# A change to a kernel

A Trainium2 kernel in raw Bass. Each change is traced through the code before it is run; then its result is given, and at the end why.

## The inputs

The reference program's inputs, by name, type and shape:

~~~text
x: float32 [32, 64, 256]
ctx_1024: float32 [32, 64, 128]
fside_BxSx2_0: float32 [32, 64, 2]
L0_xattn_Wq: float32 [256, 256]
L0_xattn_Wkv: float32 [128, 512]
L0_xattn_Wout: float32 [256, 256]
L0_xattn_bout: float32 [256]
L0_ffn_gamma: float32 [256]
L0_ffn_beta: float32 [256]
L0_ffn_mu: float32 [256, 16, 128]
L0_ffn_scale: float32 [1]
L0_ffn_W1: float32 [16, 256, 64]
L0_ffn_b1: float32 [16, 64]
L0_ffn_W2: float32 [16, 64, 256]
L0_ffn_b2: float32 [16, 256]
~~~

## The kernel

This version passes the check below. Parts that the changes do not touch are left out, as marked.

~~~python
import concourse.bass as bass
from concourse import mybir
from contextlib import ExitStack
F32 = mybir.dt.float32
F32R = mybir.dt.float32r
ALU = mybir.AluOpType
ACT = mybir.ActivationFunctionType
AX = mybir.AxisListType
P = 128
BATCH, SEQ, DIM, CDIM = 32, 64, 256, 128
TILES = BATCH * SEQ // P
KD = DIM // P
HEADS, HD = 32, 8
EXPERTS, SLOTS, HID = 16, 128, 64
ES = EXPERTS * SLOTS
AHEAD = 4
BANK = 512
LN_EPS = 1e-5
L2_EPS = 1e-12
ROPE_FREQ = (1.0, 0.01)
SAFE = 80.0
GROUPS = 4
HC = HID + 1
VC = HD + 1
VBUF = 3
NQ = 4
LATE = 5
def wait(eng, sem, value):
    if isinstance(value, int) and value <= 0:
        return
    eng.wait_ge(sem, value)
def build(nc, x, ctx_in, pos, Wq, Wkv, Wout, bout, gamma, beta, mu, scale, W1, b1, W2, b2, out):
    ctx = ExitStack()
    with ctx:
        def sb(name, *shape, dt=F32):
            return ctx.enter_context(nc.sbuf_tensor(name, list(shape), dt))
        def split(name, *shape):
            return sb(name + "_h", *shape, dt=F32R), sb(name + "_l", *shape, dt=F32R)
        def sem(name):
            return ctx.enter_context(nc.semaphore(name))
        ident = sb("ident", P, P)
        ones = sb("ones", P, P)
        wqkv = split("wqkv", P, KD + 2, DIM)
# ... lines 44 to 61 left out
        hmask = sb("hmask", P, 4)
        hmask_g = sb("hmask_g", P, 16)
        xa = sb("xa", P, TILES, DIM)
        ctile = sb("ctile", P, TILES, CDIM)
        st1 = sb("st1", P, TILES, 6)
        ln1 = sb("ln1", P, 8, TILES)
        xl = sb("xl", P, 2, DIM)
        xn = sb("xn", P, 2, DIM)
        xT = split("xT", P, 3, P)
        ra = sb("ra", P, 64, 8)
        rb = sb("rb", P, 64, 8)
        qkr = sb("qkr", P, 2, DIM)
        qT = sb("qT", P, 2, P)
        kT = sb("kT", P, 2, 4, P)
# ... lines 76 to 94 left out
        bank = [ctx.enter_context(nc.psum_tensor(f"bank{i}", [P, BANK], F32)) for i in range(8)]
# ... lines 96 to 100 left out
        mu_loaded = sem("mu_loaded")
        w12_loaded = sem("w12_loaded")
        wb_loaded = sem("wb_loaded")
        ctx_loaded = [sem("ctx_loaded0"), sem("ctx_loaded1")]
        bout_loaded = sem("bout_loaded")
        ident_step = sem("ident_step")
        consts_pool = sem("consts_pool")
# ... lines 108 to 114 left out
        muss_clamped = sem("muss_clamped")
# ... lines 116 to 118 left out
        rb_ready = sem("rb_ready")
# ... lines 120 to 134 left out
        xT_filled = sem("xT_filled")
        xT_split = sem("xT_split")
        xT_ready = sem("xT_ready")
        qk_filled = sem("qk_filled")
        v_filled = sem("v_filled")
        ropeab_done = sem("ropeab_done")
        qk_roped = sem("qk_roped")
        v_ready = sem("v_ready")
        q_filled = sem("q_filled")
        k_filled = sem("k_filled")
        q_ready = sem("q_ready")
        k0_ready = sem("k0_ready")
        k1_ready = sem("k1_ready")
# ... lines 148 to 153 left out
        pT_ready = sem("pT_ready")
# ... lines 155 to 158 left out
        oT_ready = sem("oT_ready")
        a_filled = sem("a_filled")
        x1_ready = sem("x1_ready")
# ... lines 162 to 200 left out
        ctx_d = ctx_in.rearrange("b s d -> (b s) d").rearrange("(t p) d -> p t d", p=P)
        pos_d = pos.rearrange("b s c -> (b s) c").rearrange("(t p) c -> p t c", p=P)
        out_d = out.rearrange("b s d -> (b s) d").rearrange("(t p) d -> p t d", p=P)
        def row(v, n):
            return v.rearrange("(a d) -> a d", a=1).broadcast_to([P, n])
        PER = BANK // (2 * HC)
        HG = [range(i, min(i + PER, EXPERTS)) for i in range(0, EXPERTS, PER)]
        GG = [(HG[i][0], HG[min(i + 1, len(HG) - 1)][-1] + 1) for i in range(0, len(HG), 2)]
        LB = (0, 1, 2, 5)
        HB = (4, 5, 3)
        def flat(t):
            return t[:].rearrange("p a b -> p (a b)")
        wqkv_raw = flat(pT)[:, 0:(KD + 2) * DIM].rearrange("p (k n) -> p k n", n=DIM)
        w1_raw, w2_raw = w12_raw[:, 0, :], w12_raw[:, 1, :]
        musq = [flat(eb), w12_raw[:, 0, :]]
        mu_rb = flat(eb)
# ... lines 217 to 221 left out
        XW = EXPERTS * 2 * HC
# ... lines 223 to 226 left out
        block = ctx.enter_context(nc.Block())
        @block.sync
        def _(sp):
            def load_ctx(i):
                n = TILES // 2
                sp.dma_start(ctile[:, n * i:n * i + n, :], ctx_d[:, n * i:n * i + n, :]).then_inc(ctx_loaded[i], 16)
            def store(t, p):
                sp.wait_ge(yo_ready, t + 1)
                sp.dma_start(out_d[:, t, :], yo[:, p, :]).then_inc(stored[p], 16)
            sp.dma_start(xa[:, 0:AHEAD, :], x_d[:, 0:AHEAD, :]).then_inc(x_loaded[0], 16)
            load_ctx(0)
            sp.dma_start(wqkv_raw[:, 0:KD, :], Wq.rearrange("(k p) n -> p k n", p=P)).then_inc(wqkv_loaded, 16)
            sp.dma_start(wqkv_raw[:, KD:KD + 2, :], Wkv.rearrange("p (k n) -> p k n", k=2)).then_inc(wqkv_loaded, 16)
            sp.dma_start(posb[:], pos_d).then_inc(pos_loaded, 16)
            sp.dma_start(xa[:, AHEAD:TILES, :], x_d[:, AHEAD:TILES, :]).then_inc(x_loaded[1], 16)
            sp.dma_start(scaleb[:], row(scale, 1)).then_inc(small_loaded, 16)
            sp.dma_start(boutb[:], row(bout, DIM)).then_inc(bout_loaded, 16)
            load_ctx(1)
            for k in range(KD):
                sp.dma_start(w1_raw[:, k * 1024:(k + 1) * 1024].rearrange("p (e h) -> p e h", h=HID),
                             W1[:, k * P:(k + 1) * P, :].rearrange("e p h -> p e h")).then_inc(w12_loaded, 16)
            sp.dma_start(w2_raw.rearrange("p (k d) -> p k d", d=DIM),
                         W2.rearrange("e h d -> (e h) d").rearrange("(k p) d -> p k d", p=P)).then_inc(w12_loaded, 16)
            sp.dma_start(wo[:], Wout.rearrange("(k p) n -> p k n", p=P)).then_inc(wo_loaded, 16)
            sp.dma_start(mu_raw[:], mu.rearrange("(k p) e s -> p k (e s)", p=P)).then_inc(mu_loaded, 16)
            sp.wait_ge(mu_ready, NQ * KD)
            sp.dma_start(b1b.rearrange("p e h -> p (e h)"), row(b1.rearrange("e h -> (e h)"), EXPERTS * HID))\
                .then_inc(wb_loaded, 16)
            sp.dma_start(b2s[:], b2).then_inc(wb_loaded, 16)
            sp.dma_start(gammab, row(gamma, DIM)).then_inc(wb_loaded, 16)
            sp.dma_start(betab, row(beta, DIM)).then_inc(wb_loaded, 16)
            with sp.Fori(0, TILES // 2) as i:
                for p in range(2):
                    store(i * 2 + p, p)
            for p in range(2):
                sp.wait_ge(stored[p], 16 * TILES // 2)
        @block.gpsimd
        def _(pool):
            g = nc.gpsimd
            g.memset(ident[:], 0.0).then_inc(ident_step, 1)
            pool.wait_ge(ident_step, 1)
            g.affine_select(out=ident[:], in_=ident[:], compare_op=ALU.not_equal, fill=1.0, base=0,
# ... lines 269 to 273 left out
            def rsqrt(a, r, tmp, step, base):
                n = r.shape[1]
                g.tensor_tensor(tmp[0], a, mhalf[:, 0:n], ALU.pow).then_inc(step, 1)
                g.tensor_tensor(tmp[2], a, mhalf[:, 0:n], ALU.mult).then_inc(step, 1)
                pool.wait_ge(step, base + 1)
                g.tensor_tensor(tmp[1], tmp[0], tmp[0], ALU.mult).then_inc(step, 1)
                pool.wait_ge(step, base + 3)
                g.tensor_tensor(tmp[1], tmp[1], tmp[2], ALU.mult).then_inc(step, 1)
                pool.wait_ge(step, base + 4)
                g.tensor_tensor(tmp[1], tmp[1], threehalf[:, 0:n], ALU.add).then_inc(step, 1)
                pool.wait_ge(step, base + 5)
                return g.tensor_tensor(r, tmp[0], tmp[1], ALU.mult)
            def norm_x(t):
                wait(pool, xT_filled, t - 1)
                g.tensor_scalar(xn[:, t % 2, :], xa[:, t, :], ln1[:, 4, t].unsqueeze(1), ln1[:, 6, t].unsqueeze(1),
                                ALU.subtract, ALU.mult).then_inc(xn_ready, 1)
                if t == 0:
                    pool.wait_ge(bout_loaded, 16)
                g.tensor_tensor(xa[:, t, :], xa[:, t, :], boutb[:], ALU.add).then_inc(xb_ready, 1)
            def rope_sums(t):
                pool.wait_ge(ropeab_done, t * 2 + 2)
                wait(pool, q_filled, t)
                for e in range(2):
                    g.tensor_tensor(qkr[:].rearrange("p a (n e) -> p (a n) e", e=2)[:, :, e],
                                    ra[:].rearrange("p h (c e) -> p (h c) e", e=2)[:, :, e],
                                    rb[:].rearrange("p h (c e) -> p (h c) e", e=2)[:, :, 1 - e],
                                    ALU.add).then_inc(qk_roped, 1)
            def deviations(L, t0, t1, step, base, done):
                rsqrt(L[:, 5, t0:t1], L[:, 6, t0:t1], (L[:, 1, t0:t1], L[:, 3, t0:t1], L[:, 7, t0:t1]), step, base)\
                    .then_inc(done, 1)
            def split_pool(raw, halves, base, done):
                high, low = halves
                g.tensor_copy(high, raw).then_inc(split_step, 1)
                pool.wait_ge(split_step, base + 1)
                g.tensor_tensor(low, raw, high.bitcast(F32), ALU.subtract).then_inc(done, 1)
            def split_w(j):
                raw, halves, c = (w1_raw, w1, j) if j < NQ else (w2_raw, w2, j - NQ)
                if j == 0:
                    pool.wait_ge(w12_loaded, 48)
                cols = slice(c * BANK, (c + 1) * BANK)
                split_pool(raw[:, cols], [flat(h)[:, cols] for h in halves], j, w12_ready)
            def square_mu(c):
                if c == 0:
                    pool.wait_ge(mu_loaded, 16)
                cols = slice(c * BANK, (c + 1) * BANK)
                for k in range(KD):
                    g.tensor_tensor(musq[k][:, cols], mu_raw[:, k, cols], mu_raw[:, k, cols], ALU.mult)\
                        .then_inc(musq_ready, 1)
                pool.wait_ge(musq_ready, c * 3 + 2)
                g.tensor_tensor(musq[0][:, cols], musq[0][:, cols], musq[1][:, cols], ALU.add).then_inc(musq_ready, 1)
            def mu_norms():
                pool.wait_ge(muss_clamped, NQ)
                R = [mu_r[:, i, :] for i in range(5)]
                rsqrt(R[0], R[1], (R[2], R[3], R[4]), mur_step, 0).then_inc(mur_ready, 1)
            def clear_xw():
                g.memset(w12f[:, 0:XW], 0.0).then_inc(xw_step, 1)
                pool.wait_ge(xw_step, 1)
                for b in range(2):
                    g.memset(xw[64 * b:64 * b + 64, :, b * HC + HID:b * HC + HC], 1.0).then_inc(xw_const, 1)
                pool.wait_ge(xw_const, 2)
            def scale_mu(c, k):
                if k == 0:
                    pool.wait_ge(rb_ready, c + 1)
                cols, n = slice(c * BANK, (c + 1) * BANK), c * KD + k
                g.tensor_tensor(mu_raw[:, k, cols], mu_raw[:, k, cols], mu_rb[:, cols], ALU.mult)\
                    .then_inc(muscale_step, 1)
                pool.wait_ge(muscale_step, n + 1)
                split_pool(mu_raw[:, k, cols], [h[:, k, cols] for h in mun], 2 * NQ + n, mu_ready)
            def step(s, *work):
                if s + 1 < TILES:
                    rope_sums(s + 1)
                if s + 3 < TILES:
                    norm_x(s + 3)
                for what, at in work:
                    what(*at)
# ... lines 349 to 373 left out
            def affine(t, p):
                pool.wait_ge(z_ready, t + 1)
                g.tensor_tensor(xl[:, p, :], xl[:, p, :], gammab, ALU.mult).then_inc(aff_step, 1)
                pool.wait_ge(aff_step, t + 1)
                g.tensor_tensor(xl[:, p, :], xl[:, p, :], betab, ALU.add).then_inc(xl_ready, 1)
            def row_scale(t, p):
                s = sm2[:, p, :]
                pool.wait_ge(ss_clamped, t + 1)
                rsqrt(s[:, 0:1], s[:, 3:4], (s[:, 1:2], s[:, 2:3], s[:, 4:5]), rn_step, t * 6).then_inc(rn_step, 1)
                pool.wait_ge(rn_step, t * 6 + 6)
                wait(pool, e_ready, (t - 1) * 4)
                g.tensor_tensor(rn[:, p:p + 1], s[:, 3:4], scaleb[:], ALU.mult).then_inc(rn_ready, 1)
# ... lines 386 to 402 left out
        def _(act):
            a = nc.scalar
            act.wait_ge(wqkv_loaded, 32)
            a.copy(flat(wqkv[0]), flat(wqkv_raw)).then_inc(wqkv_step, 1)
            act.wait_ge(ang_ready, 1)
            a.activation(ang[:], ang[:], ACT.Sin).then_inc(sin_ready, 1)
            def exp_group(t, gr):
                act.wait_ge(sub_done, t * 4 + gr + 1)
                g = pb[:, t % 2, gr].rearrange("p h k -> p (h k)")
                a.activation(g, g, ACT.Exp, scale=HD ** -0.5).then_inc(p_ready, 1)
            def pT_copy(t, gr):
                act.wait_ge(pT_filled, t * 4 + gr + 1)
                if gr == 0:
                    wait(act, o_filled, t)
                a.copy(pT[:, 4 * gr:4 * gr + 4, :].rearrange("p a b -> p (a b)"), bank[6 + gr % 2][:])\
                    .then_inc(pT_ready, 1)
            def v_copy(t):
                act.wait_ge(v_filled, t + 1)
                wait(act, o_filled, t - VBUF + 1)
                for b in range(2):
                    for j in range(2):
                        src = bank[6][64 * b:64 * b + 64, 0:DIM].rearrange(
                            "p (n j d) -> p n j d", j=2, d=HD)[:, :, j, :]
                        a.copy(vw[64 * j:64 * j + 64, t % VBUF, b, :, j * VC:j * VC + HD], src).then_inc(v_ready, 1)
            def q_copy(t):
                act.wait_ge(q_filled, t + 1)
                wait(act, s_filled, t * 4)
                a.copy(qT[:], bank[6][:, DIM:2 * DIM].rearrange("p (j n) -> p j n", j=2)).then_inc(q_ready, 1)
            def k1_copy(t):
                for j in range(4):
                    a.activation(kT[:, 1, j, :], bank[7][:, 3 * P:4 * P], ACT.Copy, scale=hmask[:, j:j + 1])\
                        .then_inc(k1_ready, 1)
            def oT_copy(t, b=5):
                act.wait_ge(onT_filled, t + 1)
                a.copy(oT[:], bank[b][:, 0:DIM]).then_inc(oT_ready, 1)
            def xT_high(t):
                act.wait_ge(xT_filled, t + 1)
                a.copy(flat(xT[0]), bank[7][:, 0:3 * P]).then_inc(xT_split, 1)
            def rb_copy(c):
                act.wait_ge(rb_filled, c + 1)
                a.copy(mu_rb[:, c * BANK:(c + 1) * BANK], bank[7][:]).then_inc(rb_ready, 1)
            def step(s, norms=None):
                if s >= 1:
                    pT_copy(s - 1, 3)
                if s + 1 < TILES:
                    v_copy(s + 1)
                else:
                    act.wait_ge(w12_ready, 2 * NQ)
                    sumsq(0, 0)
                exp_group(s, 0)
                if s + 2 < TILES:
                    xT_high(s + 2)
                exp_group(s, 1)
                if norms is not None:
                    rb_copy(norms)
                if s + 1 < TILES:
                    q_copy(s + 1)
                    k1_copy(s + 1)
                pT_copy(s, 0)
                exp_group(s, 2)
                pT_copy(s, 1)
                if s >= 1:
                    oT_copy(s - 1)
                exp_group(s, 3)
                pT_copy(s, 2)
            def sumsq(t, p):
                act.wait_ge(xl_ready, t + 1)
                a.activation(sq, xl[:, p, :], ACT.Square, accum_out=ss[:, p:p + 1]).then_inc(ss_ready, 1)
            def slot_exps(t, p, chunks=range(4)):
                if 0 in chunks:
                    act.wait_ge(rn_ready, t + 1)
                    wait(act, es_ready, t)
                for c in chunks:
                    act.wait_ge(l_filled, t * 4 + c + 1)
                    a.activation(eb[:, 4 * c:4 * c + 4, :].rearrange("p a b -> p (a b)"), bank[LB[c]][:], ACT.Exp,
                                 scale=rn[:, p:p + 1], bias=nshift[:]).then_inc(e_ready, 1)
            def eT_copy(t, groups):
                for gr in groups:
                    act.wait_ge(eT_filled, t * 4 + gr + 1)
                    a.copy(eT[:, 4 * gr:4 * gr + 4, :].rearrange("p a b -> p (a b)"),
                           bank[(6, 7, 0, 1)[gr]][:]).then_inc(eT_act, 1)
            def gelus(t):
                for i, (e0, e1) in enumerate(GG):
                    act.wait_ge(hn_ready, t * len(HG) + min(2 * i + 2, len(HG)))
                    a.activation(hb[:, e0:e1], hb[:, e0:e1], ACT.Gelu).then_inc(h_ready, 1)
            def gT_high(t):
                for c in range(2):
                    act.wait_ge(g_filled, t * 2 + c + 1)
                    a.copy(gT[0][:, 4 * c:4 * c + 4, :].rearrange("p a b -> p (a b)"), bank[(6, 3)[c]][:])\
                        .then_inc(gT_split, 1)
            def ffn_step(s, p, last=False, sums=True):
                eT_copy(s, range(4) if last else (0, 2))
                gelus(s)
                if not last:
                    slot_exps(s + 1, 1 - p)
                gT_high(s)
                if sums:
                    sumsq(s + 2, p)
# ... lines 501 to 521 left out
        def _(dve):
# ... lines 523 to 528 left out
            def moments(st, L, t0, t1, var_scale, var_bias, step, base, done):
                L = [L[:, i, t0:t1] for i in range(8)]
# ... lines 531 to 537 left out
                dve.wait_ge(step, base + 5)
                v.tensor_scalar(L[3], L[3], DIM / 4.0, None, ALU.mult).then_inc(step, 1)
                dve.wait_ge(step, base + 6)
                v.tensor_tensor(L[2], L[2], L[3], ALU.add).then_inc(step, 1)
# ... lines 542 to 548 left out
            PI = 3.141592653589793
            PI32 = 3.1415925
            TURN_HI, ROUND = 6.28125, 12582912.0
            TURN_LO = 2 * PI - TURN_HI
            dve.wait_ge(pos_loaded, 16)
            for f in range(2):
                v.tensor_scalar(ang[:, 1, :, :, f], posb[:], ROPE_FREQ[f], None, ALU.mult).then_inc(ang_step, 1)
            dve.wait_ge(ang_step, 2)
            v.tensor_scalar(ang[:, 0], ang[:, 1], PI / 2, None, ALU.add).then_inc(ang_step, 1)
            dve.wait_ge(ang_step, 3)
            v.tensor_scalar(turns[:], ang[:], 1 / (2 * PI), ROUND, ALU.mult, ALU.add).then_inc(ang_step, 1)
            dve.wait_ge(ang_step, 4)
            v.tensor_scalar(turns[:], turns[:], ROUND, None, ALU.subtract).then_inc(ang_step, 1)
            dve.wait_ge(ang_step, 5)
            af, tf = (z[:].rearrange("p a t c f -> p (a t c f)") for z in (ang, turns))
# ... lines 564 to 568 left out
            dve.wait_ge(ang_step, 7)
            v.tensor_scalar(af, af, PI32, -PI32, ALU.min, ALU.max).then_inc(ang_ready, 1)
            def xT_low(t):
                dve.wait_ge(xT_split, t + 1)
                v.tensor_tensor(flat(xT[1]), bank[7][:, 0:3 * P], flat(xT[0]).bitcast(F32), ALU.subtract)\
                    .then_inc(xT_ready, 1)
            def rope_products(t):
                dve.wait_ge(qk_filled, t + 1)
                src = bank[4][:].rearrange("p (h c) -> p h c", c=8)
                v.tensor_tensor(ra[:], src, cosb[:, t, :].unsqueeze(1).broadcast_to([P, 64, 8]), ALU.mult)\
                    .then_inc(ropeab_done, 1)
                v.tensor_tensor(rb[:], src, sinb[:, t, :].unsqueeze(1).broadcast_to([P, 64, 8]), ALU.mult)\
                    .then_inc(ropeab_done, 1)
            def k_copy(t):
                dve.wait_ge(k_filled, t + 1)
                wait(dve, oT_ready, t - 1)
                v.tensor_tensor(kT[:, 0], bank[5][:, DIM:DIM + P].unsqueeze(1).broadcast_to([P, 4, P]),
                                hmask[:].unsqueeze(2).broadcast_to([P, 4, P]), ALU.mult).then_inc(k0_ready, 1)
            def softmax_max(t, gr):
                dve.wait_ge(s_filled, t * 4 + gr + 1)
                v.reduce_max(mx[:, gr, :], bank[gr][:].rearrange("p (h k) -> p h k", k=SEQ), AX.X)\
                    .then_inc(max_done, 1)
            def softmax_sub(t, gr):
                dve.wait_ge(max_done, t * 4 + gr + 1)
                v.tensor_tensor(pb[:, t % 2, gr], bank[gr][:].rearrange("p (h k) -> p h k", k=SEQ),
                                mx[:, gr, :].unsqueeze(2).broadcast_to([P, 8, SEQ]), ALU.subtract)\
                    .then_inc(sub_done, 1)
            def normalise(t):
                dve.wait_ge(o_filled, t + 1)
                o = bank[4][:, 0:HEADS * VC].rearrange("p (h c) -> p h c", c=VC)
                v.reciprocal(rc[:], o[:, :, HD]).then_inc(rc_done, 1)
                dve.wait_ge(rc_done, t + 1)
                v.tensor_tensor(on[:].rearrange("p (h d) -> p h d", d=HD), o[:, :, 0:HD],
                                rc[:].unsqueeze(2).broadcast_to([P, HEADS, HD]), ALU.mult).then_inc(on_ready, 1)
            def residual(t, b=5):
                dve.wait_ge(a_filled, t + 1)
                dve.wait_ge(xb_ready, t + 1)
                v.tensor_tensor(xa[:, t, :], bank[b][:, 0:DIM], xa[:, t, :], ALU.add).then_inc(x1_ready, 1)
            def stats(t):
                dve.wait_ge(x1_ready, t + 1)
                v.bn_stats(st2[:, t, :], xa[:, t, :]).then_inc(st2_ready, 1)
            def mu_clamp(q):
                dve.wait_ge(muss_ready, q + 1)
                v.tensor_scalar(mu_r[:, 0, 4 * q:4 * q + 4], bank[7][:, 3 * P:3 * P + 4], L2_EPS * L2_EPS, None, ALU.max)\
                    .then_inc(muss_clamped, 1)
            def step(s, norms=None):
                if s + 1 < TILES:
                    rope_products(s + 1)
                softmax_max(s, 0)
                softmax_sub(s, 0)
                if s + 1 == TILES:
                    xlT_copy(0, 6)
                    clamp(0, 0)
                if s >= 2:
                    residual(s - 2)
                softmax_max(s, 1)
                softmax_sub(s, 1)
                if s + 2 < TILES:
                    xT_low(s + 2)
                if norms is not None:
                    mu_clamp(norms)
                softmax_max(s, 2)
                softmax_sub(s, 2)
                if s >= 1:
                    normalise(s - 1)
                softmax_max(s, 3)
                softmax_sub(s, 3)
                if s + 1 < TILES:
                    k_copy(s + 1)
                if s >= 2:
                    stats(s - 2)
            def center(t, p):
                wait(dve, xlT_filled, t - 1)
                v.tensor_scalar(xl[:, p, :], xa[:, t, :], ln2[:, 4, t].unsqueeze(1), ln2[:, 6, t].unsqueeze(1),
                                ALU.subtract, ALU.mult).then_inc(z_ready, 1)
            def clamp(t, p):
                dve.wait_ge(ss_ready, t + 1)
                wait(dve, rn_ready, t - 1)
                v.tensor_scalar(sm2[:, p, 0:1], ss[:, p:p + 1], L2_EPS * L2_EPS, None, ALU.max)\
                    .then_inc(ss_clamped, 1)
            def xlT_copy(t, b=2):
                dve.wait_ge(xlT_filled, t + 1)
                v.tensor_copy(flat(xlT[0]), bank[b][:, 0:DIM]).then_inc(xlT_split, 1)
                dve.wait_ge(xlT_split, t + 1)
                v.tensor_tensor(flat(xlT[1]), bank[b][:, 0:DIM], flat(xlT[0]).bitcast(F32), ALU.subtract)\
                    .then_inc(xlT_ready, 1)
# ... lines 655 to 659 left out
            for e in range(2):
# ... lines 661 to 664 left out
                v.tensor_scalar(dst.rearrange("p t c f -> p (t c) f"), ang[:, 1].rearrange("p t c f -> p (t c) f"),
                                1.0 - 2.0 * e, None, ALU.mult).then_inc(rope_ready, 1)
            dve.wait_ge(x_loaded[1], 16)
            for t in range(AHEAD, AHEAD + 6):
# ... lines 669 to 701 left out
            def xw_copy(t):
                for c in range(2):
                    dve.wait_ge(xw_filled, t * 2 + c + 1)
                    for b in range(2):
                        rows = slice(64 * b, 64 * b + 64)
                        v.tensor_tensor(xw[rows, 8 * c:8 * c + 8, b * HC:b * HC + HID],
                                        bank[2 + c][rows].rearrange("p (e h) -> p e h", h=HID),
                                        b1b[rows, 8 * c:8 * c + 8, :], ALU.add).then_inc(xw_ready, 1)
            def eT_copy(t, gr):
                dve.wait_ge(eT_filled, t * 4 + gr + 1)
                v.tensor_copy(eT[:, 4 * gr:4 * gr + 4, :].rearrange("p a b -> p (a b)"), bank[(6, 7, 0, 1)[gr]][:])\
                    .then_inc(eT_dve, 1)
            def sums(t, p):
                wait(dve, esT_filled, t)
                dve.wait_ge(e_ready, t * 4 + 4)
                v.reduce_sum(es[:], eb[:], AX.X).then_inc(es_ready, 1)
                dve.wait_ge(es_ready, t + 1)
                v.reduce_sum(rs[:, p, 0:1], es[:], AX.X).then_inc(rs_step, 1)
                dve.wait_ge(rs_step, t * 2 + 1)
                v.reciprocal(rs[:, p, 1:2], rs[:, p, 0:1]).then_inc(rs_step, 1)
            def hidden(t, last):
                for i, gr in enumerate(HG):
                    if i == 3 and not last:
                        eT_copy(t, 3)
                    n, e0 = len(gr), gr[0]
                    dve.wait_ge(h_filled, t * len(HG) + i + 1)
                    src = bank[HB[i % 3]][:, 0:n * 2 * HC].rearrange("p (n b c) -> p n b c", b=2, c=HC)
                    v.reciprocal(rh[:, e0:e0 + n, :], src[:, :, :, HID]).then_inc(rh_done, 1)
                    dve.wait_ge(rh_done, t * len(HG) + i + 1)
                    v.tensor_tensor(hb[:, e0:e0 + n], src[:, :, :, 0:HID],
                                    rh[:, e0:e0 + n, :].unsqueeze(3).broadcast_to([P, n, 2, HID]),
                                    ALU.mult).then_inc(hn_ready, 1)
            def gT_low(t):
                dve.wait_ge(esT_filled, t + 1)
                v.tensor_copy(esT[:], bank[7][0:EXPERTS, 0:P]).then_inc(esT_ready, 1)
                for c in range(2):
                    high, low = (h[:, 4 * c:4 * c + 4, :].rearrange("p a b -> p (a b)") for h in gT)
                    dve.wait_ge(gT_split, t * 2 + c + 1)
                    v.tensor_tensor(low, bank[(6, 3)[c]][:], high.bitcast(F32), ALU.subtract).then_inc(gT_ready, 1)
            def finish(t, p):
                dve.wait_ge(y_filled, t + 1)
                dve.wait_ge(rs_step, t * 2 + 2)
                if not isinstance(t, int) or t >= 2:
                    dve.wait_ge(stored[p], (t - p) * 8)
                v.scalar_tensor_tensor(out=yo[:, p, :], in0=bank[4][:, 0:DIM], scalar=rs[:, p, 1:2], in1=xa[:, t, :],
                                       op0=ALU.mult, op1=ALU.add).then_inc(yo_ready, 1)
# ... lines 748 to 781 left out
        def _(pe):
            mm = nc.tensor.matmul
            pe.wait_ge(consts_pool, 4)
            def mm3(o, a, b, first=True, last=True):
                mm(o, a[1], b[0], start=first, stop=False)
                mm(o, a[0], b[1], start=False, stop=False)
                return mm(o, a[0], b[0], start=False, stop=last)
            def transpose_x(t):
                pe.wait_ge(xn_ready, t + 1)
                pe.wait_ge(ctx_loaded[t // 8], 16)
                if t == 1:
                    pe.wait_ge(xT_ready, 1)
                wait(pe, pT_ready, (t - 2) * 4)
                for k in range(KD):
                    nc.tensor.transpose(bank[7][:, k * P:(k + 1) * P], xn[:, t % 2, k * P:(k + 1) * P], ident[:])
                nc.tensor.transpose(bank[7][:, 2 * P:3 * P], ctile[:, t, :], ident[:]).then_inc(xT_filled, 1)
            def project_qk(t):
                pe.wait_ge(xT_ready, t + 1)
                if t <= 2:
                    wait(pe, ropeab_done, t * 2)
                wait(pe, on_ready, t - 2)
                for k in range(KD):
                    mm3(bank[4][:, 0:DIM], [h[:, k, :] for h in xT], [h[:, k, :] for h in wqkv],
                        first=(k == 0), last=(k == KD - 1))
                mm3(bank[4][:, DIM:2 * DIM], [h[:, KD, :] for h in xT], [h[:, KD, :] for h in wqkv])\
                    .then_inc(qk_filled, 1)
            def project_v(t):
                wait(pe, pT_ready, (t - 1) * 4 - 1)
                if t == 1:
                    pe.wait_ge(v_ready, 4)
                mm3(bank[6][:, 0:DIM], [h[:, KD, :] for h in xT], [h[:, KD + 1, :] for h in wqkv])\
                    .then_inc(v_filled, 1)
            def transpose_kq(t):
                pe.wait_ge(qk_roped, t * 2 + 2)
                wait(pe, x1_ready, t - 2)
                if t == 1:
                    pe.wait_ge(k0_ready, 1)
                nc.tensor.transpose(bank[5][:, DIM:DIM + P], qkr[:, 1, 0:P], ident[:]).then_inc(k_filled, 1)
                pe.wait_ge(v_ready, t * 4 + 4)
                for j in range(2):
                    nc.tensor.transpose(bank[6][:, (2 + j) * P:(3 + j) * P], qkr[:, 0, j * P:(j + 1) * P], ident[:])
                pe.wait_ge(xT_ready, min(t + 2, TILES))
                if 4 <= t < 4 + NQ:
                    pe.wait_ge(muss_clamped, t - 3)
                if 9 <= t < 9 + NQ:
                    pe.wait_ge(rb_ready, t - 8)
                nc.tensor.transpose(bank[7][:, 3 * P:4 * P], qkr[:, 1, P:2 * P], ident[:]).then_inc(q_filled, 1)
            def logits(t):
                pe.wait_ge(q_ready, t + 1)
                pe.wait_ge(k0_ready, t + 1)
                pe.wait_ge(k1_ready, t * 4 + 4)
                wait(pe, sub_done, t * 4)
                for half in range(2):
                    for b in range(2):
                        for g in range(GROUPS):
                            rows, cols = slice(32 * g, 32 * g + 32), slice(64 * b, 64 * b + 64)
                            m = mm(bank[g][cols, 256 * half:256 * half + 256].rearrange("p (j n) -> p j n", j=4),
                                   qT[rows, half, cols], kT[rows, half, :, cols], start=True, stop=True)
                            if half and b:
                                m.then_inc(s_filled, 1)
            def transpose_p(t, gr):
                pe.wait_ge(p_ready, t * 4 + gr + 1)
                if gr == 0:
                    pe.wait_ge(q_ready, min(t + 2, TILES))
                    if t + 1 == TILES:
                        pe.wait_ge(xlT_ready, 1)
                if gr == 1:
                    pe.wait_ge(xT_ready, min(t + 3, TILES))
                    pe.wait_ge(k1_ready, min(t + 2, TILES) * 4)
                if gr >= 2:
                    pe.wait_ge(pT_ready, t * 4 + gr - 1)
                for i in range(4):
                    m = nc.tensor.transpose(bank[6 + gr % 2][:, i * P:(i + 1) * P],
                                            pb[:, t % 2, gr, 2 * i:2 * i + 2, :].rearrange("p h k -> p (h k)"),
                                            ident[:])
                m.then_inc(pT_filled, 1)
            def attend(t, g0):
                pe.wait_ge(pT_ready, t * 4 + g0 + 2)
                if g0 == 0:
                    pe.wait_ge(v_ready, t * 4 + 4)
                    pe.wait_ge(ropeab_done, min(t + 3, TILES) * 2)
                    wait(pe, on_ready, t)
                for g in (g0, g0 + 1):
                    for half in range(2):
                        for r in range(2):
                            n = (half * GROUPS + g) * 2 + r
                            for b in range(2):
                                m = mm(bank[4][64 * b:64 * b + 64, n * 2 * VC:(n + 1) * 2 * VC],
                                       pT[:, 4 * g + 2 * half + r, 64 * b:64 * b + 64], vw[:, t % VBUF, b, n, :],
                                       start=True, stop=True)
                if g0:
                    m.then_inc(o_filled, 1)
            def transpose_o(t, b=5):
                pe.wait_ge(on_ready, t + 1)
                if t + 1 == TILES:
                    pe.wait_ge(xlT_ready, 1)
                for k in range(KD):
                    m = nc.tensor.transpose(bank[b][:, k * P:(k + 1) * P], on[:, k * P:(k + 1) * P], ident[:])
                m.then_inc(onT_filled, 1)
            def project_out(t, b=5):
                pe.wait_ge(oT_ready, t + 1)
                for k in range(KD):
                    m = mm(bank[b][:, 0:DIM], oT[:, k * P:(k + 1) * P], wo[:, k, :], start=(k == 0), stop=(k == KD - 1))
                m.then_inc(a_filled, 1)
            def mu_sums(q):
                pe.wait_ge(musq_ready, q * 3 + 3)
                for e in range(4):
                    c = 4 * q + e
                    m = mm(bank[7][:, 3 * P + e:3 * P + e + 1], musq[0][:, c * SLOTS:(c + 1) * SLOTS], ones[:, 0:1],
                           start=True, stop=True)
                m.then_inc(muss_ready, 1)
            def spread_norms(c):
                pe.wait_ge(mur_ready, 1)
                pe.wait_ge(xT_ready, 8 + c + 3)
                for e in range(4):
                    m = mm(bank[7][:, e * SLOTS:(e + 1) * SLOTS],
                           mu_r[:, 1, 4 * c + e].unsqueeze(1).broadcast_to([P, P]), ident[:], start=True, stop=True)
                m.then_inc(rb_filled, 1)
            def step(s):
                logits(s)
                if s >= 1:
                    transpose_p(s - 1, 3)
                if s + 1 < TILES:
                    project_v(s + 1)
                else:
                    pe.wait_ge(pT_ready, s * 4 - 1)
                    transpose_xl(0, 0, 6)
                if s >= 2:
                    if s == 2:
                        pe.wait_ge(wo_loaded, 16)
                    project_out(s - 2)
                if s >= 1:
                    pe.wait_ge(pT_ready, s * 4)
                if 3 <= s < 3 + NQ:
                    mu_sums(s - 3)
                if s + 2 < TILES:
                    transpose_x(s + 2)
                if s >= 1:
                    attend(s - 1, 0)
                if 8 <= s < 8 + NQ:
                    spread_norms(s - 8)
                if s + 1 < TILES:
                    transpose_kq(s + 1)
                if s >= 1:
                    attend(s - 1, 2)
                if s + 1 == TILES:
                    pe.wait_ge(mu_ready, NQ * KD)
                transpose_p(s, 0)
                if s + 1 == TILES:
                    pe.wait_ge(sub_done, s * 4 + 1)
                    slot_logits(0, (0,))
                transpose_p(s, 1)
                if s >= 1:
                    transpose_o(s - 1)
                if s + 2 < TILES:
                    project_qk(s + 2)
                if s + 1 == TILES:
                    pe.wait_ge(sub_done, s * 4 + 2)
                    slot_logits(0, (1,))
                transpose_p(s, 2)
            def transpose_xl(t, p, b=2):
                pe.wait_ge(xl_ready, t + 1)
                wait(pe, xw_ready, t * 4 - 2)
                for k in range(KD):
                    m = nc.tensor.transpose(bank[b][:, k * P:(k + 1) * P], xl[:, p, k * P:(k + 1) * P], ident[:])
                m.then_inc(xlT_filled, 1)
            def slot_logits(t, chunks=range(4)):
                pe.wait_ge(xlT_ready, t + 1)
                for c in chunks:
                    if c < 2:
                        wait(pe, (eT_act, eT_dve)[c], (t * 2, t * 2 - 1)[c])
                    elif c == 3:
                        wait(pe, hn_ready, (t - 1) * len(HG) + 5)
                    for k in range(KD):
                        m = mm3(bank[LB[c]][:], [h[:, k, :] for h in xlT],
                                [h[:, k, c * BANK:(c + 1) * BANK] for h in mun], first=(k == 0), last=(k == KD - 1))
                    m.then_inc(l_filled, 1)
            def expand(t):
                pe.wait_ge(e_ready, t * 4 + 3)
                for c in range(2):
                    for k in range(KD):
                        m = mm3(bank[2 + c][:], [h[:, k, :] for h in xlT],
                                [h[:, k, c * BANK:(c + 1) * BANK] for h in w1], first=(k == 0), last=(k == KD - 1))
                    m.then_inc(xw_filled, 1)
            def transpose_e(t):
                for gr in range(4):
                    pe.wait_ge(e_ready, t * 4 + gr + 1)
                    for i in range(4):
                        m = nc.tensor.transpose(bank[(6, 7, 0, 1)[gr]][:, i * P:(i + 1) * P], eb[:, 4 * gr + i, :],
                                                ident[:])
                    m.then_inc(eT_filled, 1)
            def dispatch(t):
                pe.wait_ge(xw_ready, t * 4 + 4)
                for i, gr in enumerate(HG):
                    if i == 0:
                        wait(pe, yo_ready, t)
                    if i >= 3:
                        pe.wait_ge(hn_ready, t * len(HG) + i - 2)
                    for n, e in enumerate(gr):
                        m = mm(bank[HB[i % 3]][:, n * 2 * HC:(n + 1) * 2 * HC], eb[:, e, :], xw[:, e, :],
                               start=True, stop=True)
                    m.then_inc(h_filled, 1)
# ... lines 984 to 997 left out
            def contract(t):
                pe.wait_ge(esT_ready, t + 1)
                mm(bank[4][:, 0:DIM], esT[:], b2s[:], start=True, stop=False)
                for i in range(EXPERTS // 2):
                    pe.wait_ge(gT_ready, t * 2 + i // 4 + 1)
                    m = mm3(bank[4][:, 0:DIM], [h[:, i, :] for h in gT], [h[:, i, :] for h in w2],
                            first=False, last=(i == EXPERTS // 2 - 1))
                m.then_inc(y_filled, 1)
# ... lines 1006 to 1048 left out
_INS = ['x', 'ctx_1024', 'fside_BxSx2_0', 'L0_xattn_Wq', 'L0_xattn_Wkv', 'L0_xattn_Wout', 'L0_xattn_bout',
        'L0_ffn_gamma', 'L0_ffn_beta', 'L0_ffn_mu', 'L0_ffn_scale', 'L0_ffn_W1', 'L0_ffn_b1', 'L0_ffn_W2',
        'L0_ffn_b2']
def kernel(**inputs):
# ... lines 1053 to 1058 left out
    for name in _INS:
        a = _np.ascontiguousarray(inputs[name])
        arrays[f"in_{name}"] = a
        args.append(nc.dram_tensor(f"in_{name}", a.shape, _mybir.dt.from_np(a.dtype), kind="ExternalInput").ap())
    out = nc.dram_tensor("out", (BATCH, SEQ, DIM), F32, kind="ExternalOutput").ap()
# ... lines 1064 to 1067 left out
~~~

## The check

Each version is built for the chip and then run in the instruction-level simulator with its race detector on. The run must end, and the outputs must be finite and agree with the reference within bounds. A version can fail by a data race, a semaphore race, a deadlock, NaN or inf, wrong values, a read of memory that it has not written, or a refusal by the build. The simulator fills memory that was never written with NaN and refuses most reads of bytes that still belong to an earlier tile.

## Change 1, to the kernel above

~~~diff
--- before.py
+++ after.py
@@ -62,12 +62,12 @@
         hmask = sb("hmask", P, 4)
         hmask_g = sb("hmask_g", P, 16)
         xa = sb("xa", P, TILES, DIM)
-        ctile = sb("ctile", P, TILES, CDIM)
+        ctile = sb("ctile", P, 8, CDIM)
         st1 = sb("st1", P, TILES, 6)
         ln1 = sb("ln1", P, 8, TILES)
         xl = sb("xl", P, 2, DIM)
         xn = sb("xn", P, 2, DIM)
-        xT = split("xT", P, 3, P)
+        xT = split("xT", P, 2, 3, P)
         ra = sb("ra", P, 64, 8)
         rb = sb("rb", P, 64, 8)
         qkr = sb("qkr", P, 2, DIM)
@@ -101,7 +101,7 @@
         mu_loaded = sem("mu_loaded")
         w12_loaded = sem("w12_loaded")
         wb_loaded = sem("wb_loaded")
-        ctx_loaded = [sem("ctx_loaded0"), sem("ctx_loaded1")]
+        ctx_loaded = [sem("ctx_loaded0"), sem("ctx_loaded1"), sem("ctx_loaded2")]
         bout_loaded = sem("bout_loaded")
         ident_step = sem("ident_step")
         consts_pool = sem("consts_pool")
@@ -209,7 +209,7 @@
         LB = (0, 1, 2, 5)
         HB = (4, 5, 3)
         def flat(t):
-            return t[:].rearrange("p a b -> p (a b)")
+            return (t if isinstance(t, bass.AP) else t[:]).rearrange("p a b -> p (a b)")
         wqkv_raw = flat(pT)[:, 0:(KD + 2) * DIM].rearrange("p (k n) -> p k n", n=DIM)
         w1_raw, w2_raw = w12_raw[:, 0, :], w12_raw[:, 1, :]
         musq = [flat(eb), w12_raw[:, 0, :]]
@@ -227,21 +227,20 @@
         block = ctx.enter_context(nc.Block())
         @block.sync
         def _(sp):
-            def load_ctx(i):
-                n = TILES // 2
-                sp.dma_start(ctile[:, n * i:n * i + n, :], ctx_d[:, n * i:n * i + n, :]).then_inc(ctx_loaded[i], 16)
+            def load_ctx(i, t0, t1):
+                wait(sp, xT_filled, t1 - 8)
+                sp.dma_start(ctile[:, t0 % 8:t0 % 8 + t1 - t0, :], ctx_d[:, t0:t1, :]).then_inc(ctx_loaded[i], 16)
             def store(t, p):
                 sp.wait_ge(yo_ready, t + 1)
                 sp.dma_start(out_d[:, t, :], yo[:, p, :]).then_inc(stored[p], 16)
             sp.dma_start(xa[:, 0:AHEAD, :], x_d[:, 0:AHEAD, :]).then_inc(x_loaded[0], 16)
-            load_ctx(0)
+            load_ctx(0, 0, 8)
             sp.dma_start(wqkv_raw[:, 0:KD, :], Wq.rearrange("(k p) n -> p k n", p=P)).then_inc(wqkv_loaded, 16)
             sp.dma_start(wqkv_raw[:, KD:KD + 2, :], Wkv.rearrange("p (k n) -> p k n", k=2)).then_inc(wqkv_loaded, 16)
             sp.dma_start(posb[:], pos_d).then_inc(pos_loaded, 16)
             sp.dma_start(xa[:, AHEAD:TILES, :], x_d[:, AHEAD:TILES, :]).then_inc(x_loaded[1], 16)
             sp.dma_start(scaleb[:], row(scale, 1)).then_inc(small_loaded, 16)
             sp.dma_start(boutb[:], row(bout, DIM)).then_inc(bout_loaded, 16)
-            load_ctx(1)
             for k in range(KD):
                 sp.dma_start(w1_raw[:, k * 1024:(k + 1) * 1024].rearrange("p (e h) -> p e h", h=HID),
                              W1[:, k * P:(k + 1) * P, :].rearrange("e p h -> p e h")).then_inc(w12_loaded, 16)
@@ -249,6 +248,8 @@
                          W2.rearrange("e h d -> (e h) d").rearrange("(k p) d -> p k d", p=P)).then_inc(w12_loaded, 16)
             sp.dma_start(wo[:], Wout.rearrange("(k p) n -> p k n", p=P)).then_inc(wo_loaded, 16)
             sp.dma_start(mu_raw[:], mu.rearrange("(k p) e s -> p k (e s)", p=P)).then_inc(mu_loaded, 16)
+            load_ctx(1, 8, 12)
+            load_ctx(2, 12, 16)
             sp.wait_ge(mu_ready, NQ * KD)
             sp.dma_start(b1b.rearrange("p e h -> p (e h)"), row(b1.rearrange("e h -> (e h)"), EXPERTS * HID))\
                 .then_inc(wb_loaded, 16)
@@ -430,39 +431,39 @@
                 a.copy(qT[:], bank[6][:, DIM:2 * DIM].rearrange("p (j n) -> p j n", j=2)).then_inc(q_ready, 1)
             def k1_copy(t):
                 for j in range(4):
-                    a.activation(kT[:, 1, j, :], bank[7][:, 3 * P:4 * P], ACT.Copy, scale=hmask[:, j:j + 1])\
+                    a.activation(kT[:, 1, j, :], bank[5][:, 3 * P:4 * P], ACT.Copy, scale=hmask[:, j:j + 1])\
                         .then_inc(k1_ready, 1)
             def oT_copy(t, b=5):
                 act.wait_ge(onT_filled, t + 1)
                 a.copy(oT[:], bank[b][:, 0:DIM]).then_inc(oT_ready, 1)
             def xT_high(t):
                 act.wait_ge(xT_filled, t + 1)
-                a.copy(flat(xT[0]), bank[7][:, 0:3 * P]).then_inc(xT_split, 1)
+                a.copy(flat(xT[0][:, t % 2]), bank[7][:, 0:3 * P]).then_inc(xT_split, 1)
             def rb_copy(c):
                 act.wait_ge(rb_filled, c + 1)
-                a.copy(mu_rb[:, c * BANK:(c + 1) * BANK], bank[7][:]).then_inc(rb_ready, 1)
+                a.copy(mu_rb[:, c * BANK:(c + 1) * BANK], bank[6][:]).then_inc(rb_ready, 1)
             def step(s, norms=None):
                 if s >= 1:
                     pT_copy(s - 1, 3)
+                if norms is not None:
+                    rb_copy(norms)
+                exp_group(s, 0)
+                if s + 2 < TILES:
+                    xT_high(s + 2)
                 if s + 1 < TILES:
                     v_copy(s + 1)
                 else:
                     act.wait_ge(w12_ready, 2 * NQ)
                     sumsq(0, 0)
-                exp_group(s, 0)
-                if s + 2 < TILES:
-                    xT_high(s + 2)
                 exp_group(s, 1)
-                if norms is not None:
-                    rb_copy(norms)
                 if s + 1 < TILES:
                     q_copy(s + 1)
                     k1_copy(s + 1)
                 pT_copy(s, 0)
                 exp_group(s, 2)
-                pT_copy(s, 1)
                 if s >= 1:
                     oT_copy(s - 1)
+                pT_copy(s, 1)
                 exp_group(s, 3)
                 pT_copy(s, 2)
             def sumsq(t, p):
@@ -570,7 +571,7 @@
             v.tensor_scalar(af, af, PI32, -PI32, ALU.min, ALU.max).then_inc(ang_ready, 1)
             def xT_low(t):
                 dve.wait_ge(xT_split, t + 1)
-                v.tensor_tensor(flat(xT[1]), bank[7][:, 0:3 * P], flat(xT[0]).bitcast(F32), ALU.subtract)\
+                v.tensor_tensor(flat(xT[1][:, t % 2]), bank[7][:, 0:3 * P], flat(xT[0][:, t % 2]).bitcast(F32), ALU.subtract)\
                     .then_inc(xT_ready, 1)
             def rope_products(t):
                 dve.wait_ge(qk_filled, t + 1)
@@ -581,8 +582,7 @@
                     .then_inc(ropeab_done, 1)
             def k_copy(t):
                 dve.wait_ge(k_filled, t + 1)
-                wait(dve, oT_ready, t - 1)
-                v.tensor_tensor(kT[:, 0], bank[5][:, DIM:DIM + P].unsqueeze(1).broadcast_to([P, 4, P]),
+                v.tensor_tensor(kT[:, 0], bank[4][:, 3 * P:4 * P].unsqueeze(1).broadcast_to([P, 4, P]),
                                 hmask[:].unsqueeze(2).broadcast_to([P, 4, P]), ALU.mult).then_inc(k0_ready, 1)
             def softmax_max(t, gr):
                 dve.wait_ge(s_filled, t * 4 + gr + 1)
@@ -619,9 +619,9 @@
                 if s + 1 == TILES:
                     xlT_copy(0, 6)
                     clamp(0, 0)
+                softmax_max(s, 1)
                 if s >= 2:
                     residual(s - 2)
-                softmax_max(s, 1)
                 softmax_sub(s, 1)
                 if s + 2 < TILES:
                     xT_low(s + 2)
@@ -631,10 +631,10 @@
                 softmax_sub(s, 2)
                 if s >= 1:
                     normalise(s - 1)
+                if s + 1 < TILES:
+                    k_copy(s + 1)
                 softmax_max(s, 3)
                 softmax_sub(s, 3)
-                if s + 1 < TILES:
-                    k_copy(s + 1)
                 if s >= 2:
                     stats(s - 2)
             def center(t, p):
@@ -788,44 +788,42 @@
                 return mm(o, a[0], b[0], start=False, stop=last)
             def transpose_x(t):
                 pe.wait_ge(xn_ready, t + 1)
-                pe.wait_ge(ctx_loaded[t // 8], 16)
+                pe.wait_ge(ctx_loaded[0 if t < 8 else t // 4 - 1], 16)
                 if t == 1:
                     pe.wait_ge(xT_ready, 1)
                 wait(pe, pT_ready, (t - 2) * 4)
                 for k in range(KD):
                     nc.tensor.transpose(bank[7][:, k * P:(k + 1) * P], xn[:, t % 2, k * P:(k + 1) * P], ident[:])
-                nc.tensor.transpose(bank[7][:, 2 * P:3 * P], ctile[:, t, :], ident[:]).then_inc(xT_filled, 1)
+                nc.tensor.transpose(bank[7][:, 2 * P:3 * P], ctile[:, t % 8, :], ident[:]).then_inc(xT_filled, 1)
             def project_qk(t):
                 pe.wait_ge(xT_ready, t + 1)
                 if t <= 2:
                     wait(pe, ropeab_done, t * 2)
                 wait(pe, on_ready, t - 2)
+                wait(pe, k0_ready, t)
                 for k in range(KD):
-                    mm3(bank[4][:, 0:DIM], [h[:, k, :] for h in xT], [h[:, k, :] for h in wqkv],
+                    mm3(bank[4][:, 0:DIM], [h[:, t % 2, k, :] for h in xT], [h[:, k, :] for h in wqkv],
                         first=(k == 0), last=(k == KD - 1))
-                mm3(bank[4][:, DIM:2 * DIM], [h[:, KD, :] for h in xT], [h[:, KD, :] for h in wqkv])\
+                mm3(bank[4][:, DIM:2 * DIM], [h[:, t % 2, KD, :] for h in xT], [h[:, KD, :] for h in wqkv])\
                     .then_inc(qk_filled, 1)
             def project_v(t):
                 wait(pe, pT_ready, (t - 1) * 4 - 1)
                 if t == 1:
                     pe.wait_ge(v_ready, 4)
-                mm3(bank[6][:, 0:DIM], [h[:, KD, :] for h in xT], [h[:, KD + 1, :] for h in wqkv])\
+                mm3(bank[6][:, 0:DIM], [h[:, t % 2, KD, :] for h in xT], [h[:, KD + 1, :] for h in wqkv])\
                     .then_inc(v_filled, 1)
             def transpose_kq(t):
                 pe.wait_ge(qk_roped, t * 2 + 2)
+                if t == 0:
+                    pe.wait_ge(ropeab_done, 2)
+                nc.tensor.transpose(bank[4][:, 3 * P:4 * P], qkr[:, 1, 0:P], ident[:]).then_inc(k_filled, 1)
                 wait(pe, x1_ready, t - 2)
-                if t == 1:
-                    pe.wait_ge(k0_ready, 1)
-                nc.tensor.transpose(bank[5][:, DIM:DIM + P], qkr[:, 1, 0:P], ident[:]).then_inc(k_filled, 1)
+                nc.tensor.transpose(bank[5][:, 3 * P:4 * P], qkr[:, 1, P:2 * P], ident[:])
                 pe.wait_ge(v_ready, t * 4 + 4)
                 for j in range(2):
-                    nc.tensor.transpose(bank[6][:, (2 + j) * P:(3 + j) * P], qkr[:, 0, j * P:(j + 1) * P], ident[:])
-                pe.wait_ge(xT_ready, min(t + 2, TILES))
-                if 4 <= t < 4 + NQ:
-                    pe.wait_ge(muss_clamped, t - 3)
-                if 9 <= t < 9 + NQ:
-                    pe.wait_ge(rb_ready, t - 8)
-                nc.tensor.transpose(bank[7][:, 3 * P:4 * P], qkr[:, 1, P:2 * P], ident[:]).then_inc(q_filled, 1)
+                    m = nc.tensor.transpose(bank[6][:, (2 + j) * P:(3 + j) * P], qkr[:, 0, j * P:(j + 1) * P],
+                                            ident[:])
+                m.then_inc(q_filled, 1)
             def logits(t):
                 pe.wait_ge(q_ready, t + 1)
                 pe.wait_ge(k0_ready, t + 1)
@@ -847,7 +845,8 @@
                         pe.wait_ge(xlT_ready, 1)
                 if gr == 1:
                     pe.wait_ge(xT_ready, min(t + 3, TILES))
-                    pe.wait_ge(k1_ready, min(t + 2, TILES) * 4)
+                    if 3 <= t < 3 + NQ:
+                        pe.wait_ge(muss_clamped, t - 2)
                 if gr >= 2:
                     pe.wait_ge(pT_ready, t * 4 + gr - 1)
                 for i in range(4):
@@ -873,6 +872,8 @@
                     m.then_inc(o_filled, 1)
             def transpose_o(t, b=5):
                 pe.wait_ge(on_ready, t + 1)
+                pe.wait_ge(k1_ready, min(t + 3, TILES) * 4)
+                wait(pe, x1_ready, t - 1 if b == 5 else 0)
                 if t + 1 == TILES:
                     pe.wait_ge(xlT_ready, 1)
                 for k in range(KD):
@@ -892,20 +893,17 @@
                 m.then_inc(muss_ready, 1)
             def spread_norms(c):
                 pe.wait_ge(mur_ready, 1)
-                pe.wait_ge(xT_ready, 8 + c + 3)
+                pe.wait_ge(pT_ready, (8 + c) * 4 - 1)
                 for e in range(4):
-                    m = mm(bank[7][:, e * SLOTS:(e + 1) * SLOTS],
+                    m = mm(bank[6][:, e * SLOTS:(e + 1) * SLOTS],
                            mu_r[:, 1, 4 * c + e].unsqueeze(1).broadcast_to([P, P]), ident[:], start=True, stop=True)
                 m.then_inc(rb_filled, 1)
             def step(s):
                 logits(s)
                 if s >= 1:
                     transpose_p(s - 1, 3)
-                if s + 1 < TILES:
-                    project_v(s + 1)
-                else:
-                    pe.wait_ge(pT_ready, s * 4 - 1)
-                    transpose_xl(0, 0, 6)
+                if 8 <= s < 8 + NQ:
+                    spread_norms(s - 8)
                 if s >= 2:
                     if s == 2:
                         pe.wait_ge(wo_loaded, 16)
@@ -916,10 +914,15 @@
                     mu_sums(s - 3)
                 if s + 2 < TILES:
                     transpose_x(s + 2)
+                if 8 <= s < 8 + NQ:
+                    pe.wait_ge(rb_ready, s - 7)
+                if s + 1 < TILES:
+                    project_v(s + 1)
+                else:
+                    pe.wait_ge(pT_ready, s * 4 - 1)
+                    transpose_xl(0, 0, 6)
                 if s >= 1:
                     attend(s - 1, 0)
-                if 8 <= s < 8 + NQ:
-                    spread_norms(s - 8)
                 if s + 1 < TILES:
                     transpose_kq(s + 1)
                 if s >= 1:
~~~

### Trace

1. Hunks, in order.
- `ctile` goes from 16 to 8 slots; `xT` halves gain a leading dimension of 2; `ctx_loaded` gains a third semaphore.
- `flat` accepts an AP.
- SP: `load_ctx(i, t0, t1)` waits on `xT_filled`; the late loads move after `mu_raw`.
- ACT: `k1_copy` reads bank 5 at 384:512, `xT_high` writes slot `t % 2`, `rb_copy` reads bank 6. In `step`, `rb_copy` moves ahead of exp 0, `v_copy` after `xT_high`, `oT_copy` before `pT_copy(s, 1)`.
- DVE: `xT_low` slotted; `k_copy` reads bank 4 at 384:512, loses its `oT_ready` wait and moves before `softmax_max(s, 3)`; `residual` moves after `softmax_max(s, 1)`.
- PE: the `ctx_loaded` index, `project_*` slots, `project_qk` waits on `k0_ready`, `transpose_kq` uses banks 4, 5 and 6, `transpose_p` and `transpose_o` waits change, `spread_norms` moves to bank 6, `step` is reordered.

2. Space and shapes. `ctile` shrinks by 8*128*4 = 4096 bytes per partition; two `xT` halves grow by 3*128*4 each, 3072 together. Net -1024. `flat(xT[0][:, t % 2])` is [128, 384], matching `bank[7][:, 0:3 * P]`. `h[:, t % 2, k, :]` is [128, 128].

3. `ctile` ring. Load 1 covers t 8..11, writes slots 0..3 and waits `xT_filled` 4, so transposes 0..3 have finished. Load 2 covers 12..15, slots 4..7, waits 8. Indices: t=8 gives 8//4-1 = 1, t=12 gives 2, t=15 gives 2. Does SP block something PE needs? `wo`, W1, W2 and `mu_raw` are issued earlier; only the bias, gamma and beta loads and the output stores follow, already behind `mu_ready`. `transpose_x(7)` runs at PE step 5 and needs only load 0. No cycle.

4. `xT` slots. At PE step s, `transpose_x(s+2)` now precedes `project_v(s+1)`. `xT_high(s+2)` writes slot s%2; `project_v(s+1)` reads slot (s+1)%2. Slot s%2 was last read by `project_v(s)` at step s-1, ahead of the transpose whose `xT_filled` gates ACT. The Trainium skill's TensorE page has matmuls completing in program order, so that increment covers the read. At s=0, slot 0 is freed by `project_v(0)`.

5. Bank 4. `transpose_kq(s+1)` writes 384:512; `attend` uses 0:288. Rope reads of tile s+1 have ended by `qk_roped`, since Pool waits `ropeab_done`. Can `k_copy(s+1)` read bank 4 while `attend(s-1, 2)` writes it? DVE runs `normalise(s-1)` first, and it holds `dve.wait_ge(o_filled, t + 1)`, set by the last matmul of that attend. The next writer, `project_qk(s+2)`, waits `k0_ready` s+2, which is `k_copy(s+1)`. At s=0: value 2. At s=14 there is no `project_qk`, but `logits(15)` waits `k0_ready` 16 before `attend(14, 0)`. The overlap closes.

6. `k_copy` now precedes the wait on `s_filled` for group 3. Could it overwrite `kT[:, 0]` under `logits(s)`? `k_filled` s+2 comes from a PE transpose after `logits(s)`, so the reads are complete. `k1_copy` follows `q_copy`, which waits `s_filled` (s+1)*4.

7. Bank 5. `transpose_kq(s+1)` writes 384:512 after `x1_ready` s-1, so `residual(s-2)` has finished reading. `oT_copy(s-2)` ended before `project_out(s-2)`; `k1_copy(s)` before `logits(s)`. `q_filled` is now on the last q transpose, later than the k1 transpose, so `q_copy`'s wait covers `k1_copy`. `transpose_o(s-1)` waits `k1_ready` (s+2)*4, hence `k1_copy(s+1)` is over. Its `x1_ready` wait is t-1 = s-2, one short of `residual(s-2)`. Is that a hole at s=15, where no `transpose_kq` runs? `on_ready` 15 comes from `normalise(14)`, behind `residual(13)` on the strict DVE queue, and `p_ready` 62 also follows it through `softmax_sub(15, 1)`. It closes. The removed `oT_ready` wait guarded a DVE read of bank 5 that no longer exists.

8. Bank 6. At s=8, `spread_norms(0)` waits `pT_ready` 31: `pT_copy(7, 2)`, the last bank 6 reader. ACT copies after `pT_copy(7, 3)`; PE waits `rb_ready` 1 before `project_v(9)`. At s=11: `pT_ready` 43 and `rb_ready` 4. `v_copy(s+1)` ends before the q transposes through `v_ready` (s+2)*4, and `q_copy` before `transpose_p(s, 0)` through `q_ready`. Is `mur_ready` still reachable? `muss_clamped` 4 falls in DVE step 6. Even if Pool did `mu_norms` in its step 8, `rope_sums(9)` needs `q_filled` 9 and `norm_x(11)` needs `xT_filled` 10, both from PE step 7. No cycle.

9. Bank 7. `mu_sums` and `transpose_x` follow `pT_ready` s*4. `mu_clamp` follows `xT_low(s+2)`, hence the transposes. `transpose_p(s, 1)` waits `xT_ready` s+3 and, for s=3..6, `muss_clamped` s-2 = 1..4. The dropped `k1_ready` wait belonged to a read that moved to bank 5.

10. Reordered ACT. `oT_copy(s-1)` needs `transpose_o(s-1)`, which needs `transpose_p(s, 1)` (exp 1), `on_ready` s and `k1_ready`; none needs `pT_copy(s, 1)`. `transpose_p(s, 2)` needs only `pT_copy(s, 0)`. At s=15, `sumsq(0, 0)` follows exp 0, whose `sub_done` 61 precedes DVE's `clamp(0, 0)`. PE's `transpose_xl(0, 0, 6)` precedes `transpose_p(15, 0)`, which waits `xlT_ready` 1. No loop appears.

11. Prologue. `project_qk(1)` waits `k0_ready` 1, so it must follow `transpose_kq(0)` on PE. Those calls are in left-out lines (kernel tail of the PE block). The pattern inside `step` (kq of s+1 before qk of s+2) fits, and the new `if t == 0` wait on `ropeab_done` would be redundant under the other order. Undecided on the page.

12. Accumulation bits. Each group in banks 4, 5 and 6 starts and stops before another begins; the k transpose between attends lands outside 0:288 and clears no data.

13. Weighing. No fault follows from printed lines. The riskiest new access is `k_copy` reading bank 4 beside attend, closed by the `o_filled` wait in `normalise`. The remaining risk is the unseen prologue order, which would mean a deadlock. The forecast is a pass.

Verdict before the run: it passes the check (chance of passing: 80 in 100).

### Result

The version passed the check. It also gave the right result on a Trainium2 chip.

## Why change 1 passed

A near version failed with a data race:

~~~text
RaceCondition: Single-core race (core 0)
WRITE(xT_h) without proper synchronization with prior op READ(xT_h) which is PE instruction #53, but this WRITE is only synchronized with PE instructions through #50.
Prior Instruction I-2437 :  PE Matmult out=[dt.float32@bank6_set:[[512, 128], [1, 256]]] in=[dt.float32r@wqkv_h_set+768:[[1024, 128], [1, 256]], dt.float32r@xT_h_set+256:[[384, 128], [1, 128]]] start_tensor_calc=False stop_tensor_calc=True tile_size=(128, 128) tile_position=(0, 0)  update:S[v_filled]++1
Current Instruction I-546 : ACT TensorCopy wait:S[xT_filled]>=3 out=[dt.float32r@xT_h_set:[[384, 128], [1, 384]]] in=[dt.float32@bank7_set:[[512, 128], [1, 384]]]  update:S[xT_split]++1
~~~

From that version to this one (the hunks that bear on the fault; 7 others are left out):

~~~diff
--- before.py
+++ after.py
@@ -63,10 +63,10 @@
         hmask_g = sb("hmask_g", P, 16)
         xa = sb("xa", P, TILES, DIM)
-        ctile = sb("ctile", P, TILES, CDIM)
+        ctile = sb("ctile", P, 8, CDIM)
         st1 = sb("st1", P, TILES, 6)
         ln1 = sb("ln1", P, 8, TILES)
         xl = sb("xl", P, 2, DIM)
         xn = sb("xn", P, 2, DIM)
-        xT = split("xT", P, 3, P)
+        xT = split("xT", P, 2, 3, P)
         ra = sb("ra", P, 64, 8)
         rb = sb("rb", P, 64, 8)
@@ -438,5 +439,5 @@
             def xT_high(t):
                 act.wait_ge(xT_filled, t + 1)
-                a.copy(flat(xT[0]), bank[7][:, 0:3 * P]).then_inc(xT_split, 1)
+                a.copy(flat(xT[0][:, t % 2]), bank[7][:, 0:3 * P]).then_inc(xT_split, 1)
             def rb_copy(c):
                 act.wait_ge(rb_filled, c + 1)
@@ -571,5 +572,5 @@
             def xT_low(t):
                 dve.wait_ge(xT_split, t + 1)
-                v.tensor_tensor(flat(xT[1]), bank[7][:, 0:3 * P], flat(xT[0]).bitcast(F32), ALU.subtract)\
+                v.tensor_tensor(flat(xT[1][:, t % 2]), bank[7][:, 0:3 * P], flat(xT[0][:, t % 2]).bitcast(F32), ALU.subtract)\
                     .then_inc(xT_ready, 1)
             def rope_products(t):
@@ -802,7 +803,7 @@
                 wait(pe, k0_ready, t)
                 for k in range(KD):
-                    mm3(bank[4][:, 0:DIM], [h[:, k, :] for h in xT], [h[:, k, :] for h in wqkv],
+                    mm3(bank[4][:, 0:DIM], [h[:, t % 2, k, :] for h in xT], [h[:, k, :] for h in wqkv],
                         first=(k == 0), last=(k == KD - 1))
-                mm3(bank[4][:, DIM:2 * DIM], [h[:, KD, :] for h in xT], [h[:, KD, :] for h in wqkv])\
+                mm3(bank[4][:, DIM:2 * DIM], [h[:, t % 2, KD, :] for h in xT], [h[:, KD, :] for h in wqkv])\
                     .then_inc(qk_filled, 1)
             def project_v(t):
@@ -810,5 +811,5 @@
                 if t == 1:
                     pe.wait_ge(v_ready, 4)
-                mm3(bank[6][:, 0:DIM], [h[:, KD, :] for h in xT], [h[:, KD + 1, :] for h in wqkv])\
+                mm3(bank[6][:, 0:DIM], [h[:, t % 2, KD, :] for h in xT], [h[:, KD + 1, :] for h in wqkv])\
                     .then_inc(v_filled, 1)
             def transpose_kq(t):
~~~

The likeliest break is the new PE order. In `step`, `transpose_x(s + 2)` now comes before `project_v(s + 1)`, so `xT_filled` can release `xT_high(s + 2)` while `project_v(s + 1)` still reads `xT`.

The near version had one buffer, and its message names this pair. The ACT copy waits `S[xT_filled]>=3`, which is `xT_high(2)`. The prior read is the matmul with `update:S[v_filled]` on `xT_h_set+256`, the context block (2 * 128), so it is the last matmul of `project_v(1)`. The write was ordered only through PE #50 and the read is #53. #50 is likely the `ctile` transpose of tile 2, with the three matmuls of `mm3` after it.

Here `split("xT", P, 2, 3, P)` and `xT[0][:, t % 2]` send tile 2 to slot 0, while `project_v(1)` reads `h[:, t % 2, KD, :]` in slot 1. Inside the loop, slot s % 2 was last read by `project_v(s)`, issued before `transpose_x(s + 2)`. The TensorE page says matmuls complete in program order, so `xT_filled` covers that read. `xT_low` and `project_qk` use the same index.

In the kernel before the change, one buffer sufficed because `project_v(s + 1)` preceded `transpose_x(s + 2)`.

The rule: a semaphore covers only instructions up to its increment. That comes from the message and the code.

The trace in hindsight. The forecast was right. Step 4 decided it: slot s % 2 against (s + 1) % 2, with the last reader ahead of the increment. That is the near version's fault, although step 13 called `k_copy` the riskiest access.

Step 10 is false in "`transpose_p(s, 2)` needs only `pT_copy(s, 0)`". It also waits `p_ready` 4s + 3, from `exp_group(s, 2)`. ACT still issues that before `oT_copy(s-1)`, so no loop arises.

Step 11 rested on the left-out prologue. Its hint about `ropeab_done` is weak, since `rope_sums` already waits `ropeab_done` before raising `qk_roped`. The run settles that the prologue does not hang. Step 4's s=0 case and step 8's placement of the norm calls also touch unprinted calls.

To carry over. When a refill's producer is moved ahead of a consumer of the previous tile on the same engine, check that the semaphore releasing the overwrite is incremented after the last read of that slot, or that the refill goes to another slot at every reader and writer, with the last reader of that other slot ahead of the increment.
